# Macaron block: top-2 MoE feed-forward, causal linear attention, MoE feed-forward

A Trainium2 kernel in raw Bass, and a series of changes to it. Each change is traced through the code, then its result is given.

The kernel runs one routed feed-forward pass, then linear attention over 128-token tiles, then a second routed pass, with `f` numbering the two feed-forward passes. In each pass the Vector, Scalar and Pool engines build one-hot columns in `lo_hot`, the Tensor engine multiplies them into a routing table, and Pool gathers rows, which experts process in `NS` slots through rings of three buffers. The Sync engine streams expert weights into `w1b` and loads the shared weights and biases. The attention part adds the biases by matmuls into PSUM and keeps a running `state` between tiles. Ordering between engines comes from hand-written semaphores: producers attach `then_inc`, and consumers wait for a running count before they read or reuse a buffer.

## The inputs

The reference program's inputs, by name, type and shape:

~~~text
L0_attn_x: float32 [1, 2048, 128]
L0_attn_mask: bool [256, 256]
L0_attn_Wq: float32 [128, 128]
L0_attn_bq: float32 [128]
L0_attn_Wk: float32 [128, 128]
L0_attn_bk: float32 [128]
L0_attn_Wv: float32 [128, 128]
L0_attn_bv: float32 [128]
L0_attn_Wo: float32 [128, 128]
L0_attn_bo: float32 [128]
L0_ffn_Wg: float32 [128, 8]
L0_ffn_W1: float32 [8, 128, 512]
L0_ffn_b1: float32 [8, 512]
L0_ffn_W2: float32 [8, 512, 128]
L0_ffn_b2: float32 [8, 128]
~~~

## The kernel

This version passes the check below. Parts that the changes do not touch are left out, as marked.

~~~python
from contextlib import ExitStack
import concourse.bass as bass
from concourse import mybir
F32 = mybir.dt.float32
F32R = mybir.dt.float32r
BF16 = mybir.dt.bfloat16
I32 = mybir.dt.int32
U32 = mybir.dt.uint32
ALU = mybir.AluOpType
ACT = mybir.ActivationFunctionType
AX = mybir.AxisListType
P = 128
RING = 3
def at_least(eng, sem, value):
    if isinstance(value, int) and value <= 0:
        return
    eng.wait_ge(sem, value)
def macaron_kernel(nc, x_d, Wq, bq, Wk, bk, Wv, bv, Wo, bo, Wg, W1b, W2, b2, out_d):
    T, D = x_d.shape[1], x_d.shape[2]
    E, DF = W2.shape[0], W2.shape[1]
    H, DH = 16, D // 16
    NT = T // P
    FC = DF // P
    TOPK = 2
    NS = (TOPK * T + E * (P - 1)) // P
    QD = 3 * D
    VE = DH + 1
    PAD = 2 * TOPK * T
    LN_EPS, ATT_EPS = 1e-5, 1e-6
    CH = 4
    NC = NT // CH
    HOTS = ((0, 8), (8, 16), (16, 22))
    ACT_Q, POOL_Q = 22, 28
    assert D == P and NS % RING == 0 and T & (T - 1) == 0
    with ExitStack() as ctx:
        def sb(name, shape, dt=F32):
            return ctx.enter_context(nc.sbuf_tensor(name, shape, dt))
        def sem(name):
            return ctx.enter_context(nc.semaphore(name))
        banks = ctx.enter_context(nc.psum_tensor("banks", [P, 8, 512], F32))
        ident = sb("ident", [P, P])
        tri = sb("tri", [P, P])
        strict_bf = sb("strict_bf", [P, P], BF16)
        ones_bf = sb("ones_bf", [P, P], BF16)
        ones_row = sb("ones_row", [1, P], F32R)
        before = sb("before", [P, E, E])
        head_mask = sb("head_mask", [P, VE, H])
        slot_no = sb("slot_no", [P, NS])
        lane_no = sb("lane_no", [P, P], BF16)
        full_tiles = sb("full_tiles", [P, NT])
        pair_no = sb("pair_no", [P, TOPK * NT])
        own_lane = sb("own_lane", [P, 1])
        w2 = sb("w2", [P, E * DF])
        w1b = sb("w1b", [P, RING, DF + FC])
        b2_rep = sb("b2_rep", [P, P])
        b2_blk = sb("b2_blk", [P, NT, P])
        tile_mask = sb("tile_mask", [P, NT])
        wg = sb("wg", [P, E])
        w_raw = sb("w_raw", [P, 4, P])
        w_attn = sb("w_attn", [P, 4, P])
        bias = sb("bias", [1, QD + P])
        bias_hi = sb("bias_hi", [1, QD + P], F32R)
        bias_lo = sb("bias_lo", [1, QD + P], F32R)
        x = sb("x", [P, NT, P])
        xn = sb("xn", [P, NT, P])
        xnT = sb("xnT", [P, NT * P])
        stats = sb("stats", [P, NT, 6])
        m_sum = sb("m_sum", [P, NT])
        m_dif = sb("m_dif", [P, NT])
        v_sum = sb("v_sum", [P, NT])
        v_dif = sb("v_dif", [P, NT])
        mean = sb("mean", [P, NT])
        var = sb("var", [P, NT])
        std = sb("std", [P, NT])
        rstd = sb("rstd", [P, NT])
# ... lines 76 to 137 left out
        xn_rows = [nc.dram_tensor(f"xn_rows{f}", [T, D], F32).ap() for f in range(2)]
        y_rows = [nc.dram_tensor(f"y_rows{f}", [TOPK * T, D], F32).ap() for f in range(2)]
# ... lines 140 to 171 left out
        def y_bank(r): return banks[:, 5 + r, 0:P]
        def h_bank(r): return banks[:, 2 + r, :]
        w_allT_bank = banks[:, 1, 0:P]
        def xnT_bank(c): return banks[:, 2 + c, :]
# ... lines 176 to 185 left out
        def slots(eng, body):
            for r in range(RING):
                body(r, r)
            with eng.Fori(1, NS // RING - 1) as j:
                for r in range(RING):
                    body(j * RING + r, r)
            for r in range(RING):
                body(NS - RING + r, r)
        def tokens(eng, body):
            for i in range(2):
                body(i, i)
            with eng.Fori(1, NT // 2 - 1) as j:
                for r in range(2):
                    body(j * 2 + r, r)
            for i in (NT - 2, NT - 1):
                body(i, i % 2)
        block = ctx.enter_context(nc.Block())
        @block.sync
        def _(sp):
            x_v = x_d[0].rearrange("(t p) d -> p t d", p=P)
            for c in range(NC):
                sp.dma_start(x[:, c * CH:(c + 1) * CH, :], x_v[:, c * CH:(c + 1) * CH, :]).then_inc(x_in[c], 16)
            sp.dma_start(wg[:, :], Wg).then_inc(wg_in, 16)
            sp.dma_start(w2[:, :].rearrange("p (e n) -> p e n", n=P),
                         W2.rearrange("e (c p) d -> p (e c) d", p=P)).then_inc(w2_in, 16)
            for t in range(NT):
                sp.dma_start(b2_rep[t * E:(t + 1) * E, :], b2).then_inc(b2_in, 16)
            for k, w in enumerate((Wq, Wk, Wv, Wo)):
                sp.dma_start(w_raw[:, k, :], w).then_inc(attn_in, 16)
            for k, b in enumerate((bq, bk, bv, bo)):
                sp.dma_start(bias[0:1, k * P:(k + 1) * P], b.rearrange("(a d) -> a d", a=1)).then_inc(attn_in, 16)
            for f in range(2):
                rows = xn_rows[f].rearrange("(t p) d -> p t d", p=P)
                for c in range(NC):
                    sp.wait_ge(xn_ready, NT * f + CH * (c + 1))
                    sp.dma_start(rows[:, c * CH:(c + 1) * CH, :], xn[:, c * CH:(c + 1) * CH, :]).then_inc(xn_stored, 16)
                sp.wait_ge(experts_ready, f + 1)
                base = NS * f
                def stage(i, r):
                    e = sp.value_load(expert_i[0:1, bass.ds(i, 1)], min_val=0, max_val=E - 1)
                    at_least(sp, h_ps, base + i - RING + 1)
                    at_least(sp, h_biased, base + i - RING + 1)
                    sp.dma_start(w1b[:, r, :], W1b[bass.ds(e, 1), :, :].rearrange("a p n -> (a p) n")).then_inc(w1b_in[r], 16)
                slots(sp, stage)
                for r in range(RING):
                    sp.wait_ge(scattered[r], 16 * (NS // RING) * (f + 1))
                back_rows = y_rows[f].rearrange("(k t p) d -> k p t d", k=TOPK, p=P)
                for c in range(NC):
# ... lines 234 to 237 left out
            for c in range(NC):
                sp.wait_ge(x_final, CH * (c + 1))
                sp.dma_start(out_v[:, c * CH:(c + 1) * CH, :], x[:, c * CH:(c + 1) * CH, :]).then_inc(out_stored, 16)
            sp.wait_ge(out_stored, 16 * NC)
        @block.gpsimd
        def _(pool):
            g = nc.gpsimd
            g.memset(ident[:, :], 0.0).then_inc(const_step, 1)
            g.memset(tri[:, :], 1.0).then_inc(const_step, 1)
            g.memset(strict_bf[:, :], 1.0).then_inc(const_step, 1)
            g.memset(before[:, :, :], 1.0).then_inc(const_step, 1)
            g.memset(head_mask[:, :, :], 1.0).then_inc(const_step, 1)
            pool.wait_ge(const_step, 5)
            g.affine_select(out=ident[:, :], in_=ident[:, :], compare_op=ALU.not_equal, fill=1.0, base=0,
                            pattern=[[-1, P]], channel_multiplier=1).then_inc(consts, 1)
            g.memset(ones_bf[:, :], 1.0).then_inc(consts, 1)
            g.memset(ones_row[:, :].bitcast(F32), 1.0).then_inc(consts, 1)
            g.affine_select(out=before[:, :, :], in_=before[:, :, :], compare_op=ALU.is_ge, fill=0.0, base=-1,
                            pattern=[[1, E], [-1, E]], channel_multiplier=0).then_inc(consts, 1)
            g.affine_select(out=strict_bf[:, :], in_=strict_bf[:, :], compare_op=ALU.is_ge, fill=0.0, base=-1,
                            pattern=[[1, P]], channel_multiplier=-1).then_inc(consts, 1)
            flt = dict(allow_small_or_imprecise_dtypes=True)
            g.iota(slot_no[:, :], pattern=[[1, NS]], base=0, channel_multiplier=0, **flt).then_inc(consts, 1)
            g.iota(lane_no[:, :], pattern=[[1, P]], base=0, channel_multiplier=0, **flt).then_inc(consts, 1)
            g.iota(full_tiles[:, :], pattern=[[P, NT]], base=0, channel_multiplier=0, **flt).then_inc(consts, 1)
            g.iota(pair_no[:, :], pattern=[[1, TOPK * NT]], base=1, channel_multiplier=0, **flt).then_inc(consts, 1)
            g.iota(own_lane[:, :], pattern=[[0, 1]], base=0, channel_multiplier=1, **flt).then_inc(consts, 1)
            g.affine_select(out=tri[:, :], in_=tri[:, :], compare_op=ALU.is_ge, fill=0.0, base=0,
                            pattern=[[1, P]], channel_multiplier=-1).then_inc(consts, 1)
            g.affine_select(out=head_mask[:, :, :], in_=head_mask[:, :, :], compare_op=ALU.is_ge, fill=0.0, base=0,
                            pattern=[[0, VE], [-DH, H]], channel_multiplier=1).then_inc(const_step, 1)
            pool.wait_ge(const_step, 6)
            g.affine_select(out=head_mask[:, :, :], in_=head_mask[:, :, :], compare_op=ALU.is_ge, fill=0.0,
                            base=DH - 1, pattern=[[0, VE], [DH, H]], channel_multiplier=-1).then_inc(consts, 1)
            g.memset(tile_mask[:, :], 1.0).then_inc(const_step, 1)
            pool.wait_ge(const_step, 7)
            g.affine_select(out=tile_mask[:, :], in_=tile_mask[:, :], compare_op=ALU.is_ge, fill=0.0, base=0,
                            pattern=[[-E, NT]], channel_multiplier=1).then_inc(const_step, 1)
            pool.wait_ge(const_step, 8)
            g.affine_select(out=tile_mask[:, :], in_=tile_mask[:, :], compare_op=ALU.is_ge, fill=0.0, base=E - 1,
                            pattern=[[E, NT]], channel_multiplier=-1).then_inc(const_step, 1)
            pool.wait_ge(const_step, 9)
            g.memset(vx[:, :, :, :], 1.0).then_inc(consts, 1)
            g.memset(state[:, :], 0.0).then_inc(consts, 1)
            pool.wait_ge(b2_in, 16 * NT)
            g.tensor_tensor(b2_blk[:, :, :], b2_rep[:, :].unsqueeze(1).to_broadcast([P, NT, P]),
                            tile_mask[:, :].unsqueeze(2).to_broadcast([P, NT, P]), ALU.mult).then_inc(b2_blk_ready, 1)
            def ffn_moves(f):
                pool.wait_ge(hi_ready, f + 1)
                KT = TOPK * NT
                g.tensor_tensor(hi_val[:, :, 1, :], hi_hot[:, :, :],
                                pair_no[:, :].unsqueeze(2).to_broadcast([P, KT, NS]), ALU.mult).then_inc(pair_ready, 1)
                for q in range(POOL_Q, KT):
                    g.tensor_scalar(lo_hot[:, q, :], lane_no[:, :], lo_f[:, q:q + 1], None,
                                    ALU.is_equal).then_inc(pair_ready, 1)
                pool.wait_ge(xn_stored, 16 * NC * (f + 1))
                pool.wait_ge(table_ready, f + 1)
                lag = 7
                for n in range(NS + lag):
                    if n < NS:
                        at_least(pool, xg_ps, NS * f + n - RING + 1)
                        g.indirect_dma_start(
                            out=xg[:, n % RING, :], out_offset=None, in_=xn_rows[f][:, :],
                            in_offset=bass.IndirectOffsetOnAxis(ap=src_row[:, n:n + 1], axis=0),
                        ).then_inc(gathered[n % RING], 16)
                    i = n - lag
                    if i >= 0:
                        pool.wait_ge(y_sb, NS * f + i + 1)
                        g.indirect_dma_start(
                            out=y_rows[f][:, :],
                            out_offset=bass.IndirectOffsetOnAxis(ap=dst_row[:, i:i + 1], axis=0),
                            in_=y_tile[:, i % RING, :], in_offset=None,
                            bounds_check=TOPK * T - 1, oob_is_err=False,
                        ).then_inc(scattered[i % RING], 16)
            def add_first(f):
                pool.wait_ge(b2_added, NT * (f + 1))
                for t in range(NT):
                    pool.wait_ge(y0_weighted, NT * f + t + 1)
                    g.tensor_tensor(y_back[:, 0, t, :], y_back[:, 0, t, :], x[:, t, :], ALU.add).then_inc(x_first, 1)
            ffn_moves(0)
            add_first(0)
            def outer(i, r):
                pool.wait_ge(phi_sb, i + 1)
                pool.wait_ge(v_sb, i + 1)
                at_least(pool, prefix_ps, i - 1)
                k4 = qk[:, r, P:2 * P].rearrange("p (h d) -> p h d", h=H).unsqueeze(1).to_broadcast([P, DH, H, DH])
                v4 = vx[:, r, 0:DH, :].unsqueeze(3).to_broadcast([P, DH, H, DH])
                o4 = kv[:, r, :, :].rearrange("p e (h d) -> p e h d", h=H)
                g.tensor_tensor(o4, k4, v4, ALU.mult).then_inc(kv_sb, 1)
            tokens(pool, outer)
            ffn_moves(1)
            add_first(1)
        @block.scalar
        def _(act):
            s = nc.scalar
            def ln_std(k):
                act.wait_ge(var_ready, k + 1)
                s.activation(std[:, :], var[:, :], ACT.Sqrt).then_inc(std_ready, 1)
            def ffn(f):
                ln_std(2 * f)
                for c in range(NC):
                    act.wait_ge(xnT_ps, NC * f + c + 1)
                    s.copy(xnT[:, c * CH * P:(c + 1) * CH * P], xnT_bank(c)).then_inc(xnT_sb, 1)
                if f == 0:
                    act.wait_ge(attn_w_ps, 1)
                    s.copy(w_attn[:, :, :].rearrange("p k n -> p (k n)"), banks[:, 7, :]).then_inc(attn_w_sb, 1)
                act.wait_ge(lo_ready, f + 1)
                for q in range(ACT_Q, POOL_Q):
                    ins = s.activation(off[:, q - ACT_Q, :], lane_no[:, :], ACT.Square, scale=-1.0,
                                       bias=lo_f[:, q:q + 1])
                ins.then_inc(off_ready, 1)
                act.wait_ge(off_ready, f + 1)
                s.activation(lo_hot[:, ACT_Q:POOL_Q, :], off[:, :, :], ACT.Relu, scale=-1.0,
                             bias=tri[:, P - 1:P]).then_inc(act_hot_ready, 1)
                act.wait_ge(gap_ready, f + 1)
                s.activation(gap_exp[:, :], gap[:, :], ACT.Exp).then_inc(gap_exp_ready, 1)
                s.activation(warm[:, :], gap[:, 0:1], ACT.Gelu_apprx_tanh)
                base = NS * f
                def rows(i, r):
                    act.wait_ge(xg_ps, base + i + 1)
                    at_least(act, h_ps, base + i - RING + 1)
                    s.copy(xgT[:, r, :], xg_bank).then_inc(xg_sb, 1)
                def step(i, r, lead=True):
                    if lead:
                        rows(i + 2, (r + 2) % RING)
                    act.wait_ge(h_biased, base + i + 1)
                    at_least(act, y_ps, base + i - RING + 1)
                    s.activation(h_act[:, r, :], h_pre[:, r, :], ACT.Gelu_apprx_tanh).then_inc(h_gelu, 1)
                rows(0, 0)
                rows(1, 1)
# ... lines 368 to 372 left out
                for r in range(RING):
                    step(NS - RING + r, r, lead=(r + 2 < RING))
                act.wait_ge(w_allT_ps, f + 1)
                s.copy(w_allT[:, :], w_allT_bank).then_inc(w_allT_sb, 1)
                for t in range(NT):
                    if t % CH == 0:
                        act.wait_ge(y_loaded[t // CH], 16 * TOPK * (f + 1))
                    s.activation(y_back[:, 0, t, :], y_back[:, 0, t, :], ACT.Copy,
                                 scale=half_w[:, 0, t:t + 1]).then_inc(y0_weighted, 1)
            ffn(0)
            ln_std(1)
            def norm(i, r):
                at_least(act, xa_ps, i - 1)
                s.activation(xa[:, r, :], x[:, bass.ds(i, 1), :].rearrange("p a d -> p (a d)"), ACT.Identity,
                             bias=shift[:, bass.ds(i, 1)], scale=rstd[:, bass.ds(i, 1)]).then_inc(xa_sb, 1)
            def pre(i, r):
                act.wait_ge(xa_ps, i + 1)
                at_least(act, qkv_ps, i - 1)
                s.copy(xaT[:, r, :], xa_bank).then_inc(xaT_sb, 1)
                act.wait_ge(qkv_ps, i + 1)
                at_least(act, exp_sb, i - 1)
                s.activation(neg[:, r, :], qkv_bank[:, 0:2 * P], ACT.Relu, scale=-1.0).then_inc(neg_sb, 1)
                at_least(act, kv_sb, i - 1)
                at_least(act, state_ps, i - 1)
                s.copy(vx[:, r, 0:DH, :], qkv_bank[:, 2 * P:QD].rearrange("p (h d) -> p d h", h=H)).then_inc(v_sb, 1)
                act.wait_ge(neg_sb, i + 1)
                at_least(act, phi_sb, i - 1)
                s.activation(expo[:, r, :], neg[:, r, :], ACT.Exp, scale=-1.0).then_inc(exp_sb, 1)
            def post(i, r):
                act.wait_ge(m_ps, i + 1)
                at_least(act, proj_ps, i - 1)
                s.copy(mT[:, r, :], m_bank).then_inc(mT_sb, 1)
            act.wait_ge(consts, 14)
            act.wait_ge(shift_ready, 1)
            norm(0, 0)
            norm(1, 1)
            pre(0, 0)
            pre(1, 1)
            norm(2, 0)
            def attn(i, r, lead=True):
                act.wait_ge(qT_ps, i + 1)
                at_least(act, inter_ps, i - 1)
                s.copy(qT[:, r, :], qT_bank).then_inc(qT_sb, 1)
                if not (isinstance(i, int) and i == 0):
                    post(i - 1, 1 - r)
                if lead:
                    pre(i + 2, r)
                if lead and not (isinstance(i, int) and i == NT - 3):
                    norm(i + 3, 1 - r)
# ... lines 422 to 431 left out
        def _(dve):
            v = nc.vector
            steps = [0]
            def link(ins):
                steps[0] += 1
                ins.then_inc(dve_step, 1)
                dve.wait_ge(dve_step, steps[0])
            def ln_moments(k):
                me, mo = stats[:, :, 1], stats[:, :, 4]
                v.tensor_tensor(m_sum[:, :], me, mo, ALU.add).then_inc(dve_step, 1)
                v.tensor_tensor(v_sum[:, :], stats[:, :, 2], stats[:, :, 5], ALU.add).then_inc(dve_step, 1)
                steps[0] += 2
                link(v.tensor_tensor(m_dif[:, :], me, mo, ALU.subtract))
                v.tensor_scalar(mean[:, :], m_sum[:, :], 0.5, None, ALU.mult).then_inc(dve_step, 1)
                steps[0] += 1
                link(v.scalar_tensor_tensor(out=v_dif[:, :], in0=m_dif[:, :], scalar=0.25, in1=m_dif[:, :],
                                            op0=ALU.mult, op1=ALU.mult))
                link(v.scalar_tensor_tensor(out=v_dif[:, :], in0=v_sum[:, :], scalar=1.0 / D, in1=v_dif[:, :],
                                            op0=ALU.mult, op1=ALU.add))
                v.tensor_scalar(var[:, :], v_dif[:, :], LN_EPS, None, ALU.add).then_inc(var_ready, 1)
                dve.wait_ge(std_ready, k + 1)
                link(v.reciprocal(rstd[:, :], std[:, :]))
                if k == 1:
                    v.scalar_tensor_tensor(out=shift[:, :], in0=mean[:, :], scalar=-1.0, in1=rstd[:, :],
                                           op0=ALU.mult, op1=ALU.mult).then_inc(shift_ready, 1)
            def gate_and_route(f):
# ... lines 458 to 503 left out
                KT = TOPK * NT
# ... lines 505 to 509 left out
                for a, b in HOTS:
                    v.tensor_tensor(lo_hot[:, a:b, :], lane_no[:, :].unsqueeze(1).to_broadcast([P, b - a, P]),
                                    lo_f[:, a:b].unsqueeze(2).to_broadcast([P, b - a, P]),
                                    ALU.is_equal).then_inc(hot_ready, 1)
                both = logit[:, :, :].unsqueeze(1).to_broadcast([P, TOPK, NT, E])
                link(v.tensor_tensor(picked[:, :, :, :], is_rank[:, :, :, :], both, ALU.mult))
                link(v.tensor_reduce(top[:, :, :], picked[:, :, :, :], AX.X, ALU.add))
                v.tensor_tensor(gap[:, :], top[:, 1, :], top[:, 0, :], ALU.subtract).then_inc(gap_ready, 1)
                link(v.tensor_tensor(past[:, :, :], slot_no[:, :].unsqueeze(2).to_broadcast([P, NS, E]),
                                     end_tile[:, :].unsqueeze(1).to_broadcast([P, NS, E]), ALU.is_ge))
                link(v.tensor_reduce(expert_f[:, :], past[:, :, :], AX.X, ALU.add))
                v.tensor_scalar(expert_w[:, :], expert_f[:, :], float(E - 1), float(DF), ALU.min, ALU.mult).then_inc(dve_step, 1)
                steps[0] += 1
                v.tensor_scalar(expert_i[:, :], expert_f[:, :], float(E - 1), None, ALU.min).then_inc(experts_ready, 1)
                dve.wait_ge(back_ps, f + 1)
                link(v.tensor_copy(back[:, :], back_bank))
                v.tensor_scalar(empty[:, :], back[:, NS:2 * NS], 0.0, float(PAD), ALU.is_equal, ALU.mult).then_inc(dve_step, 1)
                steps[0] += 1
                link(v.scalar_tensor_tensor(out=row_f[:, :], in0=back[:, NS:2 * NS], scalar=float(P), in1=back[:, 0:NS],
                                            op0=ALU.mult, op1=ALU.add))
                link(v.scalar_tensor_tensor(out=dst_row[:, :], in0=row_f[:, :], scalar=-float(P), in1=empty[:, :],
                                            op0=ALU.add, op1=ALU.add))
                v.tensor_scalar(src_row[:, :], dst_row[:, :], T - 1, None, ALU.bitwise_and).then_inc(table_ready, 1)
                dve.wait_ge(gap_exp_ready, f + 1)
                link(v.tensor_scalar(gap_den[:, :], gap_exp[:, :], 1.0, 2.0, ALU.add, ALU.mult))
                link(v.reciprocal(half_w[:, 0, :], gap_den[:, :]))
                link(v.tensor_tensor(half_w[:, 1, :], half_w[:, 0, :], gap_exp[:, :], ALU.mult))
                link(v.tensor_tensor(w_pair[:, :, :, :], is_rank[:, :, :, :],
                                     half_w[:, :, :].unsqueeze(3).to_broadcast([P, TOPK, NT, E]), ALU.mult))
                v.tensor_tensor(w_all[:, :, :], w_pair[:, 0, :, :], w_pair[:, 1, :, :], ALU.add).then_inc(w_all_ready, 1)
            def experts(f):
                base = NS * f
                def hidden(i, r):
                    dve.wait_ge(h_ps, base + i + 1)
                    at_least(dve, h_gelu, base + i - RING + 1)
                    v.tensor_tensor(h_pre[:, r, :].rearrange("p (c n) -> p c n", c=FC),
                                    h_bank(r).rearrange("p (c n) -> p c n", c=FC),
                                    w1b[:, r, DF:DF + FC].unsqueeze(2).to_broadcast([P, FC, P]),
                                    ALU.add).then_inc(h_biased, 1)
                def output(j, r):
                    i = j * RING + r
                    dve.wait_ge(y_ps, base + i + 1)
                    at_least(dve, scattered[r], j * 16 + 16 * (NS // RING) * f)
                    v.tensor_copy(y_tile[:, r, :], y_bank(r)).then_inc(y_sb, 1)
                LAG = 2
                hidden(0, 0)
                hidden(1, 1)
                hidden(2, 2)
                output(0, 0)
                with dve.Fori(1, NS // RING) as j:
                    for r in range(RING):
                        hidden(j * RING + r, r)
                        output(j if r >= LAG else j - 1, (r - LAG) % RING)
                output(NS // RING - 1, RING - 2)
                output(NS // RING - 1, RING - 1)
            def combine(f):
                dve.wait_ge(b2_ps, f + 1)
                for t in range(NT):
                    v.tensor_tensor(x[:, t, :], banks[:, 2 + t // CH, (t % CH) * P:(t % CH + 1) * P], x[:, t, :],
                                    ALU.add).then_inc(b2_added, 1)
                for t in range(NT):
                    dve.wait_ge(x_first, NT * f + t + 1)
                    v.scalar_tensor_tensor(out=x[:, t, :], in0=y_back[:, 1, t, :],
                                           scalar=half_w[:, 1, t:t + 1], in1=y_back[:, 0, t, :],
                                           op0=ALU.mult, op1=ALU.add).then_inc(x_final if f else dve_step, 1)
                    if f == 0 and t:
                        dve.wait_ge(dve_step, steps[0] + t)
                        v.bn_stats(stats[:, t - 1, :], x[:, t - 1, :]).then_inc(stats_ready, 1)
                if f == 0:
                    steps[0] += NT
                    dve.wait_ge(dve_step, steps[0])
                    v.bn_stats(stats[:, NT - 1, :], x[:, NT - 1, :]).then_inc(stats_ready, 1)
                    dve.wait_ge(stats_ready, NT)
            for t in range(NT):
                if t % CH == 0:
                    dve.wait_ge(x_in[t // CH], 16)
                v.bn_stats(stats[:, t, :], x[:, t, :]).then_inc(dve_step, 1)
            steps[0] += NT
            dve.wait_ge(dve_step, steps[0])
            ln_moments(0)
            gate_and_route(0)
            dve.wait_ge(attn_in, 16 * 8)
            link(v.tensor_copy(bias_hi[:, :], bias[:, :]))
            v.tensor_tensor(bias_lo[:, :], bias[:, :], bias_hi[:, :].bitcast(F32), ALU.subtract).then_inc(bias_split, 1)
            experts(0)
            combine(0)
            ln_moments(1)
            def phi(i, r):
                dve.wait_ge(exp_sb, i + 1)
                at_least(dve, local_sb, i - 1)
                at_least(dve, kv_sb, i - 1)
                at_least(dve, state_ps, i - 1)
                v.scalar_tensor_tensor(out=qk[:, r, :], in0=qkv_bank[:, 0:2 * P], scalar=0.0, in1=expo[:, r, :],
                                       op0=ALU.max, op1=ALU.add).then_inc(phi_sb, 1)
            def attend(i, r):
                first = isinstance(i, int) and i == 0
# ... lines 606 to 608 left out
                v.tensor_tensor(prod[:, :].rearrange("p (b e n) -> p b e n", b=3, n=P),
                                prefix_bank.rearrange("p b (e n) -> p b e n", n=P), q4, ALU.mult).then_inc(prod_sb, 1)
                dve.wait_ge(prod_sb, i + 1)
                at_least(dve, nd_sb, i)
                v.tensor_reduce(local[:, :, :].rearrange("p e h -> p (e h)"),
                                prod[:, :].rearrange("p (g d) -> p g d", d=DH), AX.X, ALU.add).then_inc(local_sb, 1)
                dve.wait_ge(state_ps, i + 1)
                v.tensor_tensor(state[:, :], state_bank, head_mask[:, :, :].rearrange("p e h -> p (e h)"),
                                ALU.mult).then_inc(state_sb, 1)
                dve.wait_ge(local_sb, i + 1)
                dve.wait_ge(inter_ps, i + 1)
                v.tensor_tensor(nd[:, :, :].rearrange("p e h -> p (e h)"), inter_bank,
                                local[:, :, :].rearrange("p e h -> p (e h)"), ALU.add).then_inc(nd_sb, 1)
                if not first:
                    residual(i - 1)
                dve.wait_ge(nd_sb, i + 1)
                v.tensor_scalar(den[:, :], nd[:, DH, :], ATT_EPS, None, ALU.add).then_inc(den_sb, 1)
                dve.wait_ge(den_sb, i + 1)
                v.reciprocal(rden[:, :], den[:, :]).then_inc(rden_sb, 1)
# ... lines 628 to 631 left out
                v.tensor_tensor(merged[:, r, :].rearrange("p (h d) -> p d h", h=H), nd[:, 0:DH, :],
                                rden[:, :].unsqueeze(1).to_broadcast([P, DH, H]), ALU.mult).then_inc(merged_sb, 1)
            def residual(i):
                dve.wait_ge(proj_ps, i + 1)
                xt = x[:, bass.ds(i, 1), :].rearrange("p a d -> p (a d)")
                v.tensor_tensor(xt, proj_bank, xt, ALU.add).then_inc(x_attn, 1)
            def moments(i):
                dve.wait_ge(x_attn, i + 1)
                v.bn_stats(stats[:, bass.ds(i, 1), :].rearrange("p a d -> p (a d)"),
                           x[:, bass.ds(i, 1), :].rearrange("p a d -> p (a d)")).then_inc(stats_ready, 1)
            phi(0, 0)
            def attn(i, r, phis=True):
                if phis:
                    phi(i + 1, 1 - r)
                attend(i, r)
# ... lines 647 to 661 left out
        def _(pe):
            mm = nc.tensor.matmul
            pe.wait_ge(consts, 14)
            def gate(f):
                def turn(c):
                    for t in range(c * CH, (c + 1) * CH):
                        pe.wait_ge(xn_ready, NT * f + t + 1)
                        last = pe.transpose(xnT_bank(c)[:, (t % CH) * P:(t % CH + 1) * P], xn[:, t, :], ident[:, :])
                    last.then_inc(xnT_ps, 1)
                def logits(c):
                    pe.wait_ge(xnT_sb, NC * f + c + 1)
                    for t in range(c * CH, (c + 1) * CH):
                        last = mm(logit_bank[:, t * E:(t + 1) * E], xnT[:, t * P:(t + 1) * P], wg[:, :],
                                  start=True, stop=True)
                    if c == NC - 1:
                        last.then_inc(logits_ps, 1)
                if f == 0:
                    pe.wait_ge(wg_in, 16)
                turn(0)
                for c in range(1, NC):
                    turn(c)
                    logits(c - 1)
                logits(NC - 1)
                if f == 0:
                    pe.wait_ge(attn_in, 16 * 8)
                    for k in range(4):
                        last = pe.transpose(banks[:, 7, k * P:(k + 1) * P], w_raw[:, k, :], ident[:, :])
                    last.then_inc(attn_w_ps, 1)
                    pe.wait_ge(attn_w_sb, 1)
            def route(f):
                pe.wait_ge(chosen_ready, f + 1)
                for t in range(NT):
                    mm(count_bank, ones_bf[:, :], chosen[:, t, :], start=(t == 0), stop=(t == NT - 1))
                for t in range(NT - 1):
                    left = NT - 1 - t
                    mm(before_bank[:, (t + 1) * E:], ones_bf[:, :],
                       chosen[:, t, :].unsqueeze(1).to_broadcast([P, left, E]), start=(t == 0),
# ... lines 699 to 702 left out
                KT = TOPK * NT
                pe.wait_ge(pair_ready, (KT - POOL_Q + 1) * f + 1)
                for q in range(KT):
                    for k, (a, _) in enumerate(HOTS):
                        if q == a:
                            pe.wait_ge(hot_ready, (len(HOTS) + 1) * f + 1 + k + 1)
                    if q == ACT_Q:
                        pe.wait_ge(act_hot_ready, f + 1)
                    if q >= POOL_Q:
                        pe.wait_ge(pair_ready, (KT - POOL_Q + 1) * f + 1 + q - POOL_Q + 1)
                    last = mm(back_bank, lo_hot[:, q, :], hi_val[:, q, :, :].rearrange("p a s -> p (a s)"),
                              start=(q == 0), stop=(q == KT - 1))
                last.then_inc(back_ps, 1)
            def experts(f):
                base = NS * f
                pe.wait_ge(table_ready, f + 1)
                if f == 0:
                    pe.wait_ge(w2_in, 16)
                def hidden(j, r, ahead):
                    i = j * RING + r + ahead
                    q = (r + ahead) % RING
                    fills = j + (r + ahead) // RING + 1
                    pe.wait_ge(w1b_in[q], fills * 16 + 16 * (NS // RING) * f)
                    pe.wait_ge(xg_sb, base + i + 1)
                    at_least(pe, h_biased, base + i - RING + 1)
                    for c in range(FC):
                        last = mm(h_bank(q)[:, c * P:(c + 1) * P], w1b[:, q, c * P:(c + 1) * P], xgT[:, q, :],
                                  start=True, stop=True)
                    last.then_inc(h_ps, 1)
                def output(i, r):
                    col = pe.value_load(expert_w[0:1, bass.ds(i, 1)], min_val=0, max_val=(E - 1) * DF)
                    pe.wait_ge(h_gelu, base + i + 1)
                    at_least(pe, y_sb, base + i - RING + 1)
                    for c in range(FC):
                        last = mm(y_bank(r), h_act[:, r, c * P:(c + 1) * P], w2[:, bass.ds(col + c * P, P)],
                                  start=(c == 0), stop=(c == FC - 1))
                    last.then_inc(y_ps, 1)
                def transposed_rows(j, r, ahead):
                    slot_r = (r + ahead) % RING
                    fills = j + (r + ahead) // RING + 1
                    pe.wait_ge(gathered[slot_r], fills * 16 + 16 * (NS // RING) * f)
                    at_least(pe, xg_sb, base + j * RING + r + ahead)
                    pe.transpose(xg_bank, xg[:, slot_r, :], ident[:, :]).then_inc(xg_ps, 1)
                def step(j, r, last=False):
                    i = j * RING + r
                    if not (last and r + 2 >= RING):
                        transposed_rows(j, r, 2)
                    if not (last and r + 1 >= RING):
                        hidden(j, r, 1)
                    if not (isinstance(i, int) and i == 0):
                        output(i - 1, (r - 1) % RING)
                transposed_rows(0, 0, 0)
                transposed_rows(0, 1, 0)
                hidden(0, 0, 0)
                for r in range(RING):
                    step(0, r)
                with pe.Fori(1, NS // RING - 1) as j:
                    for r in range(RING):
                        step(j, r)
                for r in range(RING):
                    step(NS // RING - 1, r, last=True)
                output(NS - 1, (NS - 1) % RING)
                if f == 0:
                    pe.wait_ge(b2_blk_ready, 1)
                pe.wait_ge(w_all_ready, f + 1)
                pe.transpose(w_allT_bank, w_all[:, :, :].rearrange("p t e -> p (t e)"), ident[:, :]).then_inc(w_allT_ps, 1)
                pe.wait_ge(w_allT_sb, f + 1)
                pe.wait_ge(y_sb, NS * (f + 1))
                for c in range(NC):
                    last = mm(banks[:, 2 + c, :], w_allT[:, :],
                              b2_blk[:, c * CH:(c + 1) * CH, :].rearrange("p t n -> p (t n)"), start=True, stop=True)
                last.then_inc(b2_ps, 1)
            gate(0)
            route(0)
            experts(0)
            wqkv = w_attn[:, 0:3, :].rearrange("p k n -> p (k n)")
            def turn_x(i, r):
                pe.wait_ge(xa_sb, i + 1)
                at_least(pe, xaT_sb, i)
                at_least(pe, qT_sb, i - 1)
                pe.transpose(xa_bank, xa[:, r, :], ident[:, :]).then_inc(xa_ps, 1)
            def project(i, r):
                at_least(pe, phi_sb, i)
                at_least(pe, exp_sb, i)
                mm(qkv_bank, ones_row[:, :], bias_hi[:, 0:QD], start=True, stop=False)
                mm(qkv_bank, ones_row[:, :], bias_lo[:, 0:QD], start=False, stop=False)
                pe.wait_ge(xaT_sb, i + 1)
                mm(qkv_bank, xaT[:, r, :], wqkv, start=False, stop=True).then_inc(qkv_ps, 1)
            def turn_m(i, r):
                pe.wait_ge(merged_sb, i + 1)
                at_least(pe, x_attn, i)
                pe.transpose(m_bank, merged[:, r, :], ident[:, :]).then_inc(m_ps, 1)
            def out_proj(i, r):
                pe.wait_ge(mT_sb, i + 1)
                mm(proj_bank, ones_row[:, :], bias_hi[:, QD:], start=True, stop=False)
                mm(proj_bank, ones_row[:, :], bias_lo[:, QD:], start=False, stop=False)
                mm(proj_bank, mT[:, r, :], w_attn[:, 3, :], start=False, stop=True).then_inc(proj_ps, 1)
            def attn(i, r, lead=True):
                first = isinstance(i, int) and i == 0
                pe.wait_ge(phi_sb, i + 1)
                pe.wait_ge(xaT_sb, i + 2 if lead else NT)
                pe.transpose(qT_bank, qk[:, r, 0:P], ident[:, :]).then_inc(qT_ps, 1)
                pe.wait_ge(kv_sb, i + 1)
                at_least(pe, prod_sb, i)
                n = VE // 3
                for b in range(2):
                    mm(prefix_bank[:, b, :], tri[:, :], kv[:, r, b * n:(b + 1) * n, :].rearrange("p e n -> p (e n)"),
                       start=True, stop=True)
                mm(prefix_bank[:, 2, 0:2 * P], tri[:, :], kv[:, r, 2 * n:, :].rearrange("p e n -> p (e n)"),
                   start=True, stop=True)
                mm(prefix_bank[:, 2, 2 * P:], tri[:, :], qk[:, r, P:2 * P], start=True, stop=True).then_inc(prefix_ps, 1)
                if not first:
                    turn_m(i - 1, 1 - r)
                if lead:
                    turn_x(i + 2, r)
                pe.wait_ge(qT_sb, i + 1)
                if not first:
                    pe.wait_ge(state_sb, i)
                at_least(pe, nd_sb, i)
                mm(inter_bank, qT[:, r, :], state[:, :], start=True, stop=True).then_inc(inter_ps, 1)
                mm(state_bank, qk[:, r, P:2 * P], vx[:, r, :, :].rearrange("p e h -> p (e h)"),
                   start=first, stop=True, skip_group_check=True).then_inc(state_ps, 1)
                if not first:
                    out_proj(i - 1, 1 - r)
                if lead:
                    project(i + 2, r)
            pe.wait_ge(bias_split, 1)
            for i in range(2):
                turn_x(i, i)
# ... lines 832 to 844 left out
_INS = ['L0_attn_x', 'L0_attn_Wq', 'L0_attn_bq', 'L0_attn_Wk', 'L0_attn_bk', 'L0_attn_Wv', 'L0_attn_bv',
        'L0_attn_Wo', 'L0_attn_bo', 'L0_ffn_Wg', 'W1b', 'L0_ffn_W2', 'L0_ffn_b2']
def kernel(**inputs):
# ... lines 848 to 853 left out
    E, D, DF = W1.shape
    inputs['W1b'] = _np.concatenate([W1, b1.reshape(E, DF // P, P).transpose(0, 2, 1)], axis=2)
    arrays, args = {}, []
    for name in _INS:
        a = _np.ascontiguousarray(inputs[name])
        arrays[f"in_{name}"] = a
        args.append(nc.dram_tensor(f"in_{name}", a.shape, _mybir.dt.from_np(a.dtype), kind="ExternalInput").ap())
    shape = inputs['L0_attn_x'].shape
    out = nc.dram_tensor("out_0", shape, _mybir.dt.float32, kind="ExternalOutput").ap()
# ... lines 863 to 866 left out
~~~

## The check

Each version is built for the chip and then run in the instruction-level simulator with its race detector on. The run must end, and the outputs must be finite and agree with the reference within bounds. A version can fail by a data race (a PSUM bank conflict among them), a semaphore race, a deadlock, NaN or inf, wrong values, a read of memory that it has not written, or a refusal by the build. The simulator fills memory that was never written with NaN and refuses most reads of bytes that still belong to an earlier tile.

## Change 1, to the kernel above

~~~diff
--- before.py
+++ after.py
@@ -29,8 +29,8 @@
     LN_EPS, ATT_EPS = 1e-5, 1e-6
     CH = 4
     NC = NT // CH
-    HOTS = ((0, 8), (8, 16), (16, 22))
-    ACT_Q, POOL_Q = 22, 28
+    HOTS = ((0, 8), (8, 16), (16, 20))
+    ACT_Q, POOL_Q = 20, 30
     assert D == P and NS % RING == 0 and T & (T - 1) == 0
     with ExitStack() as ctx:
         def sb(name, shape, dt=F32):
@@ -42,7 +42,7 @@
         tri = sb("tri", [P, P])
         strict_bf = sb("strict_bf", [P, P], BF16)
         ones_bf = sb("ones_bf", [P, P], BF16)
-        ones_row = sb("ones_row", [1, P], F32R)
+        ones2 = sb("ones2", [2, P], F32R)
         before = sb("before", [P, E, E])
         head_mask = sb("head_mask", [P, VE, H])
         slot_no = sb("slot_no", [P, NS])
@@ -58,9 +58,11 @@
         wg = sb("wg", [P, E])
         w_raw = sb("w_raw", [P, 4, P])
         w_attn = sb("w_attn", [P, 4, P])
-        bias = sb("bias", [1, QD + P])
-        bias_hi = sb("bias_hi", [1, QD + P], F32R)
-        bias_lo = sb("bias_lo", [1, QD + P], F32R)
+        bias = sb("bias", [2, QD + P])
+        bias_hi = sb("bias_hi", [2, QD + P], F32R)
+        bias_lo = sb("bias_lo", [2, QD + P])
+        bias_2 = sb("bias_2", [2, QD + P], F32R)
+        row_0 = sb("row_0", [2, 1])
         x = sb("x", [P, NT, P])
         xn = sb("xn", [P, NT, P])
         xnT = sb("xnT", [P, NT * P])
@@ -213,7 +215,8 @@
             for k, w in enumerate((Wq, Wk, Wv, Wo)):
                 sp.dma_start(w_raw[:, k, :], w).then_inc(attn_in, 16)
             for k, b in enumerate((bq, bk, bv, bo)):
-                sp.dma_start(bias[0:1, k * P:(k + 1) * P], b.rearrange("(a d) -> a d", a=1)).then_inc(attn_in, 16)
+                for a in range(2):
+                    sp.dma_start(bias[a:a + 1, k * P:(k + 1) * P], b.rearrange("(a d) -> a d", a=1)).then_inc(attn_in, 16)
             for f in range(2):
                 rows = xn_rows[f].rearrange("(t p) d -> p t d", p=P)
                 for c in range(NC):
@@ -251,7 +254,7 @@
             g.affine_select(out=ident[:, :], in_=ident[:, :], compare_op=ALU.not_equal, fill=1.0, base=0,
                             pattern=[[-1, P]], channel_multiplier=1).then_inc(consts, 1)
             g.memset(ones_bf[:, :], 1.0).then_inc(consts, 1)
-            g.memset(ones_row[:, :].bitcast(F32), 1.0).then_inc(consts, 1)
+            g.memset(ones2[:, :].bitcast(F32), 1.0).then_inc(consts, 1)
             g.affine_select(out=before[:, :, :], in_=before[:, :, :], compare_op=ALU.is_ge, fill=0.0, base=-1,
                             pattern=[[1, E], [-1, E]], channel_multiplier=0).then_inc(consts, 1)
             g.affine_select(out=strict_bf[:, :], in_=strict_bf[:, :], compare_op=ALU.is_ge, fill=0.0, base=-1,
@@ -588,9 +591,14 @@
             dve.wait_ge(dve_step, steps[0])
             ln_moments(0)
             gate_and_route(0)
-            dve.wait_ge(attn_in, 16 * 8)
+            dve.wait_ge(attn_in, 16 * 12)
+            v.tensor_scalar(row_0[:, :], own_lane[0:2, :], 0.0, None, ALU.is_equal).then_inc(dve_step, 1)
+            steps[0] += 1
             link(v.tensor_copy(bias_hi[:, :], bias[:, :]))
-            v.tensor_tensor(bias_lo[:, :], bias[:, :], bias_hi[:, :].bitcast(F32), ALU.subtract).then_inc(bias_split, 1)
+            link(v.tensor_tensor(bias_lo[:, :], bias[:, :], bias_hi[:, :].bitcast(F32), ALU.subtract))
+            link(v.tensor_scalar(bias_lo[:, :], bias_lo[:, :], own_lane[0:2, 0:1], None, ALU.mult))
+            v.scalar_tensor_tensor(out=bias_2[:, :], in0=bias_hi[:, :].bitcast(F32), scalar=row_0[:, 0:1],
+                                   in1=bias_lo[:, :], op0=ALU.mult, op1=ALU.add).then_inc(bias_split, 1)
             experts(0)
             combine(0)
             ln_moments(1)
@@ -784,8 +792,7 @@
             def project(i, r):
                 at_least(pe, phi_sb, i)
                 at_least(pe, exp_sb, i)
-                mm(qkv_bank, ones_row[:, :], bias_hi[:, 0:QD], start=True, stop=False)
-                mm(qkv_bank, ones_row[:, :], bias_lo[:, 0:QD], start=False, stop=False)
+                mm(qkv_bank, ones2[:, :], bias_2[:, 0:QD], start=True, stop=False)
                 pe.wait_ge(xaT_sb, i + 1)
                 mm(qkv_bank, xaT[:, r, :], wqkv, start=False, stop=True).then_inc(qkv_ps, 1)
             def turn_m(i, r):
@@ -794,8 +801,7 @@
                 pe.transpose(m_bank, merged[:, r, :], ident[:, :]).then_inc(m_ps, 1)
             def out_proj(i, r):
                 pe.wait_ge(mT_sb, i + 1)
-                mm(proj_bank, ones_row[:, :], bias_hi[:, QD:], start=True, stop=False)
-                mm(proj_bank, ones_row[:, :], bias_lo[:, QD:], start=False, stop=False)
+                mm(proj_bank, ones2[:, :], bias_2[:, QD:], start=True, stop=False)
                 mm(proj_bank, mT[:, r, :], w_attn[:, 3, :], start=False, stop=True).then_inc(proj_ps, 1)
             def attn(i, r, lead=True):
                 first = isinstance(i, int) and i == 0
~~~

The change folds the two bias matmuls into one two-row matmul on `ones2` and `bias_2`, loads each bias twice, and moves the engine boundaries in `lo_hot`. Two things are to be checked: whether the `attn_in` value awaited in `gate` implies that every `w_raw` load has landed, and whether the `HOTS`, `ACT_Q` and `POOL_Q` ranges cover every `lo_hot` column before `route` reads it.

The `sp` block issues four `w_raw` loads and, under `for a in range(2)`, eight `bias` loads. Each carries `.then_inc(attn_in, 16)`, so `attn_in` ends at 12 × 16 = 192. The Vector engine waits for `16 * 12`. In `gate` the Tensor engine has `pe.wait_ge(attn_in, 16 * 8)`, which is 128, and then transposes `w_raw[:, k, :]` for four values of `k`.

All twelve loads are issued with no wait between them and share one semaphore. The Trainium skill's page "DMA: Bandwidth & Descriptors" states that completion is not FIFO per issuing engine and that only a full count shows that the data has landed. The eight bias loads alone supply 8 × 16 = 128. The wait can therefore pass while `w_raw` is still unwritten, on the chip as well: a semaphore race.

For `lo_hot`, `HOTS` covers columns 0 to 19, `ACT_Q:POOL_Q` covers 20 to 29, and `range(POOL_Q, KT)` starts at 30. The ranges meet without gap or overlap, so the fault is the `attn_in` wait.

Verdict: it fails with a semaphore race.

Result: the version failed with a semaphore race.

~~~text
SemaphoreRace: PE (I-2490) waits for semaphore $107 attn_in >= 128, which can be met by SP (I-74) (incremented it to 16), SP (I-75) (incremented it to 32), SP (I-76) (incremented it to 48), SP (I-77) (incremented it to 64), SP (I-78) (incremented it to 80), SP (I-79) (incremented it to 96), SP (I-80) (incremented it to 112), SP (I-81) (incremented it to 128) and also by SP (I-78) (incremented it to 80), SP (I-79) (incremented it to 96), SP (I-80) (incremented it to 112), SP (I-81) (incremented it to 128), SP (I-82) (incremented it to 144), SP (I-83) (incremented it to 160), SP (I-84) (incremented it to 176), SP (I-85) (incremented it to 192): on hardware the wait may pass after either.
~~~

## Change 2, to the kernel above

~~~diff
--- before.py
+++ after.py
@@ -282,14 +282,13 @@
             pool.wait_ge(b2_in, 16 * NT)
             g.tensor_tensor(b2_blk[:, :, :], b2_rep[:, :].unsqueeze(1).to_broadcast([P, NT, P]),
                             tile_mask[:, :].unsqueeze(2).to_broadcast([P, NT, P]), ALU.mult).then_inc(b2_blk_ready, 1)
+            g.memset(vx[:, :, :, :], 1.0).then_inc(consts, 1)
+            g.memset(state[:, :], 0.0).then_inc(consts, 1)
             def ffn_moves(f):
                 pool.wait_ge(hi_ready, f + 1)
                 KT = TOPK * NT
                 g.tensor_tensor(hi_val[:, :, 1, :], hi_hot[:, :, :],
                                 pair_no[:, :].unsqueeze(2).to_broadcast([P, KT, NS]), ALU.mult).then_inc(pair_ready, 1)
-                for q in range(POOL_Q, KT):
-                    g.tensor_scalar(lo_hot[:, q, :], lane_no[:, :], lo_f[:, q:q + 1], None,
-                                    ALU.is_equal).then_inc(pair_ready, 1)
                 pool.wait_ge(xn_stored, 16 * NC * (f + 1))
                 pool.wait_ge(table_ready, f + 1)
                 lag = 7
@@ -341,17 +340,8 @@
                 if f == 0:
                     act.wait_ge(attn_w_ps, 1)
                     s.copy(w_attn[:, :, :].rearrange("p k n -> p (k n)"), banks[:, 7, :]).then_inc(attn_w_sb, 1)
-                act.wait_ge(lo_ready, f + 1)
-                for q in range(ACT_Q, POOL_Q):
-                    ins = s.activation(off[:, q - ACT_Q, :], lane_no[:, :], ACT.Square, scale=-1.0,
-                                       bias=lo_f[:, q:q + 1])
-                ins.then_inc(off_ready, 1)
-                act.wait_ge(off_ready, f + 1)
-                s.activation(lo_hot[:, ACT_Q:POOL_Q, :], off[:, :, :], ACT.Relu, scale=-1.0,
-                             bias=tri[:, P - 1:P]).then_inc(act_hot_ready, 1)
                 act.wait_ge(gap_ready, f + 1)
                 s.activation(gap_exp[:, :], gap[:, :], ACT.Exp).then_inc(gap_exp_ready, 1)
-                s.activation(warm[:, :], gap[:, 0:1], ACT.Gelu_apprx_tanh)
                 base = NS * f
                 def rows(i, r):
                     act.wait_ge(xg_ps, base + i + 1)
~~~

The change adds memsets of `vx` and `state` after the `b2_blk` product and removes the `lo_hot` writes on the Pool and Scalar engines and the `warm` activation. Two things are to be checked: whether the added memsets are ordered before every later access to `vx` and `state`, and whether every `act_hot_ready` and `pair_ready` count awaited in `route` is reached with its `lo_hot` columns written.

After `pool.wait_ge(const_step, 9)` Pool already issues `g.memset(vx[:, :, :, :], 1.0).then_inc(consts, 1)` and the `state` memset. Next come `pool.wait_ge(b2_in, 16 * NT)`, the `b2_blk` product, and the same two memsets again. `b2_in` counts loads issued by `sp`, and Pool waits on `consts` nowhere in between. The second `vx` memset thus writes bytes whose first write nothing has shown complete: a data race. This pair alone would not harm a chip. The Trainium skill's page "GPSIMD Engine Reference" has each core serve its own sixteen partitions of one instruction after another, and both memsets store 1.0.

The diff also deletes the Relu carrying `.then_inc(act_hot_ready, 1)` and the `POOL_Q` loop. `route` still waits for `act_hot_ready` at 1 when `q == ACT_Q`, and for `pair_ready` at 2 when `q` is 28, though `ffn_moves(0)` raises it once. That second fault would park the Tensor engine, but later: `route` first needs `pair_ready` at 1 from the `hi_val` product, which Pool issues after the repeated memsets.

Verdict: it fails with a data race.

Result: the version failed with a data race.

~~~text
RaceCondition: Single-core race (core 0)
WRITE(vx) without proper synchronization with prior op WRITE(vx) which is Pool instruction #27, but this WRITE is only synchronized with Pool instructions through #26.
Prior Instruction I-503 :  PL Memset wait:S[const_step]>=9 out=[dt.float32@vx_set:[[288, 128], [1, 288]]] mode=Const constant=1065353216  update:S[consts]++1
Current Instruction I-507 :  PL Memset out=[dt.float32@vx_set:[[288, 128], [1, 288]]] mode=Const constant=1065353216  update:S[consts]++1
~~~

## Change 3, to the kernel above

~~~diff
--- before.py
+++ after.py
@@ -42,7 +42,7 @@
         tri = sb("tri", [P, P])
         strict_bf = sb("strict_bf", [P, P], BF16)
         ones_bf = sb("ones_bf", [P, P], BF16)
-        ones_row = sb("ones_row", [1, P], F32R)
+        ones2 = sb("ones2", [2, P], F32R)
         before = sb("before", [P, E, E])
         head_mask = sb("head_mask", [P, VE, H])
         slot_no = sb("slot_no", [P, NS])
@@ -58,9 +58,11 @@
         wg = sb("wg", [P, E])
         w_raw = sb("w_raw", [P, 4, P])
         w_attn = sb("w_attn", [P, 4, P])
-        bias = sb("bias", [1, QD + P])
-        bias_hi = sb("bias_hi", [1, QD + P], F32R)
-        bias_lo = sb("bias_lo", [1, QD + P], F32R)
+        bias = sb("bias", [2, QD + P])
+        bias_hi = sb("bias_hi", [2, QD + P], F32R)
+        bias_lo = sb("bias_lo", [2, QD + P])
+        bias_2 = sb("bias_2", [2, QD + P], F32R)
+        row_0 = sb("row_0", [2, 1])
         x = sb("x", [P, NT, P])
         xn = sb("xn", [P, NT, P])
         xnT = sb("xnT", [P, NT * P])
@@ -213,7 +215,8 @@
             for k, w in enumerate((Wq, Wk, Wv, Wo)):
                 sp.dma_start(w_raw[:, k, :], w).then_inc(attn_in, 16)
             for k, b in enumerate((bq, bk, bv, bo)):
-                sp.dma_start(bias[0:1, k * P:(k + 1) * P], b.rearrange("(a d) -> a d", a=1)).then_inc(attn_in, 16)
+                for a in range(2):
+                    sp.dma_start(bias[a:a + 1, k * P:(k + 1) * P], b.rearrange("(a d) -> a d", a=1)).then_inc(attn_in, 16)
             for f in range(2):
                 rows = xn_rows[f].rearrange("(t p) d -> p t d", p=P)
                 for c in range(NC):
@@ -251,7 +254,7 @@
             g.affine_select(out=ident[:, :], in_=ident[:, :], compare_op=ALU.not_equal, fill=1.0, base=0,
                             pattern=[[-1, P]], channel_multiplier=1).then_inc(consts, 1)
             g.memset(ones_bf[:, :], 1.0).then_inc(consts, 1)
-            g.memset(ones_row[:, :].bitcast(F32), 1.0).then_inc(consts, 1)
+            g.memset(ones2[:, :].bitcast(F32), 1.0).then_inc(consts, 1)
             g.affine_select(out=before[:, :, :], in_=before[:, :, :], compare_op=ALU.is_ge, fill=0.0, base=-1,
                             pattern=[[1, E], [-1, E]], channel_multiplier=0).then_inc(consts, 1)
             g.affine_select(out=strict_bf[:, :], in_=strict_bf[:, :], compare_op=ALU.is_ge, fill=0.0, base=-1,
@@ -588,9 +591,14 @@
             dve.wait_ge(dve_step, steps[0])
             ln_moments(0)
             gate_and_route(0)
-            dve.wait_ge(attn_in, 16 * 8)
+            dve.wait_ge(attn_in, 16 * 12)
+            v.tensor_scalar(row_0[:, :], own_lane[0:2, :], 0.0, None, ALU.is_equal).then_inc(dve_step, 1)
+            steps[0] += 1
             link(v.tensor_copy(bias_hi[:, :], bias[:, :]))
-            v.tensor_tensor(bias_lo[:, :], bias[:, :], bias_hi[:, :].bitcast(F32), ALU.subtract).then_inc(bias_split, 1)
+            link(v.tensor_tensor(bias_lo[:, :], bias[:, :], bias_hi[:, :].bitcast(F32), ALU.subtract))
+            link(v.tensor_scalar(bias_lo[:, :], bias_lo[:, :], own_lane[0:2, 0:1], None, ALU.mult))
+            v.scalar_tensor_tensor(out=bias_2[:, :], in0=bias_hi[:, :].bitcast(F32), scalar=row_0[:, 0:1],
+                                   in1=bias_lo[:, :], op0=ALU.mult, op1=ALU.add).then_inc(bias_split, 1)
             experts(0)
             combine(0)
             ln_moments(1)
@@ -683,7 +691,7 @@
                     logits(c - 1)
                 logits(NC - 1)
                 if f == 0:
-                    pe.wait_ge(attn_in, 16 * 8)
+                    pe.wait_ge(attn_in, 16 * 12)
                     for k in range(4):
                         last = pe.transpose(banks[:, 7, k * P:(k + 1) * P], w_raw[:, k, :], ident[:, :])
                     last.then_inc(attn_w_ps, 1)
@@ -784,8 +792,7 @@
             def project(i, r):
                 at_least(pe, phi_sb, i)
                 at_least(pe, exp_sb, i)
-                mm(qkv_bank, ones_row[:, :], bias_hi[:, 0:QD], start=True, stop=False)
-                mm(qkv_bank, ones_row[:, :], bias_lo[:, 0:QD], start=False, stop=False)
+                mm(qkv_bank, ones2[:, :], bias_2[:, 0:QD], start=True, stop=False)
                 pe.wait_ge(xaT_sb, i + 1)
                 mm(qkv_bank, xaT[:, r, :], wqkv, start=False, stop=True).then_inc(qkv_ps, 1)
             def turn_m(i, r):
@@ -794,8 +801,7 @@
                 pe.transpose(m_bank, merged[:, r, :], ident[:, :]).then_inc(m_ps, 1)
             def out_proj(i, r):
                 pe.wait_ge(mT_sb, i + 1)
-                mm(proj_bank, ones_row[:, :], bias_hi[:, QD:], start=True, stop=False)
-                mm(proj_bank, ones_row[:, :], bias_lo[:, QD:], start=False, stop=False)
+                mm(proj_bank, ones2[:, :], bias_2[:, QD:], start=True, stop=False)
                 mm(proj_bank, mT[:, r, :], w_attn[:, 3, :], start=False, stop=True).then_inc(proj_ps, 1)
             def attn(i, r, lead=True):
                 first = isinstance(i, int) and i == 0
~~~

The change loads each bias into two partitions, builds `bias_2` on the Vector engine, and replaces each pair of bias matmuls with one matmul on `ones2`. Two things are to be checked: whether `bias_2` holds the high part in row 0 and the remainder in row 1 when `bias_split` is raised, and whether every `attn_in` wait implies that the loads its engine reads have landed.

`own_lane` holds the partition number, so on two partitions it is 0 and 1, and `row_0` becomes 1 and 0. It is ready: `gate_and_route(0)` waits for `back_ps`, which the Tensor engine raises only after `pe.wait_ge(consts, 14)`, all fourteen constants. Both rows of `bias` hold the same values. `bias_lo` is the remainder times `own_lane`: 0 in row 0, the remainder in row 1. `bias_2` adds `bias_hi` times `row_0`, giving the high part in row 0 and the remainder in row 1. The first `link` counts the `row_0` step too, and each later `link` waits for the full `dve_step` count, so every input is complete. `ones2` then sums both rows, and the Tensor engine passes `pe.wait_ge(bias_split, 1)` before its first `turn_x`.

`attn_in` receives four `w_raw` loads and 4 × 2 bias loads, 12 × 16 = 192. The Vector engine and `gate` both wait for `16 * 12`. That is the whole total, so every load has landed whatever order they finish in.

Verdict: it passes the check.

Result: the version passed the check.
